# A change to a kernel

A Trainium2 kernel in raw Bass. Each change is traced through the code before it is run; then its result is given, and at the end why.

## The inputs

The reference program's inputs, by name, type and shape:

~~~text
L0_attn_x: float32 [16, 512, 128]
L0_attn_Wq: float32 [128, 128]
L0_attn_Wk: float32 [128, 128]
L0_attn_Wv: float32 [128, 128]
L0_attn_Wproj: float32 [128, 128]
L0_attn_lambda_q1: float32 [4]
L0_attn_lambda_k1: float32 [4]
L0_attn_lambda_q2: float32 [4]
L0_attn_lambda_k2: float32 [4]
L0_ffn_ln1_w: float32 [128]
L0_ffn_ln2_w: float32 [128]
L0_ffn_Wq: float32 [128, 128]
L0_ffn_Wk: float32 [128, 32]
L0_ffn_Wv: float32 [128, 32]
L0_ffn_Wo: float32 [128, 128]
L0_ffn_Wr: float32 [128, 8]
L0_ffn_Wg: float32 [8, 128, 256]
L0_ffn_Wu: float32 [8, 128, 256]
L0_ffn_Wd: float32 [8, 256, 128]
L1_attn_Wq: float32 [8, 128, 128]
L1_attn_bq: float32 [8, 128]
L1_attn_Wk: float32 [8, 128, 128]
L1_attn_bk: float32 [8, 128]
L1_attn_Wv: float32 [8, 128, 128]
L1_attn_bv: float32 [8, 128]
L1_attn_Wo: float32 [8, 128, 128]
L1_attn_bo: float32 [8, 128]
L1_attn_ln1_s: float32 [8, 128]
L1_attn_ln1_b: float32 [8, 128]
L1_attn_W1: float32 [8, 128, 512]
L1_attn_b1: float32 [8, 512]
L1_attn_W2: float32 [8, 512, 128]
L1_attn_b2: float32 [8, 128]
L1_attn_ln2_s: float32 [8, 128]
L1_attn_ln2_b: float32 [8, 128]
L1_ffn_fast_b: float32 [16, 16]
L1_ffn_w_fc: float32 [512, 128]
L1_ffn_w_proj: float32 [128, 512]
L1_ffn_u: float32 [512, 16]
L1_ffn_v: float32 [16, 128]
L1_ffn_gate: float32 []
~~~

## The kernel

This version passes the check below. Parts that the changes do not touch are left out, as marked.

~~~python
from contextlib import ExitStack
import concourse.bass as bass
from concourse import mybir
F32 = mybir.dt.float32
BF16 = mybir.dt.bfloat16
ALU = mybir.AluOpType
ACT = mybir.ActivationFunctionType
AX = mybir.AxisListType
P = 128
SEQ = 512
NT = SEQ // P
HD = 8
# ... lines 13 to 30 left out
def tile_of(T, b, t):
    return T[:, ds(NT * b + t, 1), :].rearrange("p a d -> p (a d)")
def grouped_attention(nc, C, XT, H, R, NB):
# ... lines 34 to 44 left out
    with ExitStack() as ctx:
        def sb(name, shape, dt=F32):
            return ctx.enter_context(nc.sbuf_tensor("ga_" + name, shape, dt))
# ... lines 48 to 96 left out
        one = sb("one", [P, 2, NT, E])
# ... lines 98 to 111 left out
        S = ctx.enter_context(nc.psum_tensor("ga_S", [P, 6, 512], F32))
        O = ctx.enter_context(nc.psum_tensor("ga_O", [P, 512], F32))
        M = ctx.enter_context(nc.psum_tensor("ga_M", [P, 512], F32))
# ... lines 115 to 187 left out
        def pe_program(pe):
# ... lines 189 to 221 left out
            def project_v(c):
                bank_free()
                for t in range(NT):
                    last = pe.matmul(M[:, t * 32:(t + 1) * 32], xnT[:, t * P:(t + 1) * P], wv[:, :],
                                     start=(t == 0), stop=(t == NT - 1), skip_group_check=True)
                last.then_inc(v_filled, 1)
                taken[0] = (v_taken, c + 1)
            def turn_max(c):
                bank_free()
                pe.wait_ge(shift_ready, c + 1)
                for t in range(NT):
                    last = pe.transpose(Mb[0:48, t * P:(t + 1) * P],
                                        mp[:, t, :, :, :].rearrange("p i j h -> p (i j h)"),
                                        C["identb"][:, :])
                last.then_inc(m_turned, 1)
                taken[0] = (mT_copied, c + 1)
            def turn_o(b, g):
                bank_free()
                pe.wait_ge(o_copied, 4 * b + g + 1)
                for t in range(NT):
                    last = pe.transpose(M[:, t * P:(t + 1) * P], oT[:, t * P:(t + 1) * P],
                                        C["ident"][:, :])
                last.then_inc(o_turned, 1)
                taken[0] = (o_used, 4 * b + g + 1)
            def turn_y(p):
                bank_free()
                pe.wait_ge(y_ready, p + 1)
                for t in range(NT):
                    last = pe.transpose(M[:, t * P:(t + 1) * P], y[:, t, :],
                                        C["ident"][:, :])
                last.then_inc(yT_filled, 1)
                taken[0] = (yT_copied, p + 1)
            def project_out(p):
                bank_free()
                for t in range(NT):
                    last = pe.matmul(M[:, t * P:(t + 1) * P], yT[:, t * P:(t + 1) * P], wout[:, :],
                                     start=(t == 0), stop=(t == NT - 1), skip_group_check=True)
                last.then_inc(proj_filled, 1)
                taken[0] = (sum_done, p + 1)
            def turn_h(r):
                bank_free()
                pe.wait_ge(row_ready, r + 1)
                for t in range(NT):
                    last = pe.transpose(M[:, t * P:(t + 1) * P], rows[:, r % 2, t, 0:P],
                                        C["ident"][:, :])
                last.then_inc(h_turned, 1)
                taken[0] = (h_copied, r + 1)
            def route(r):
                bank_free()
                for t in range(NT):
                    last = pe.matmul(M[:, t * E:(t + 1) * E], hT[:, t * P:(t + 1) * P], wr[:, :],
                                     start=(t == 0), stop=(t == NT - 1), skip_group_check=True)
                last.then_inc(logits_filled, 1)
                taken[0] = (logits_taken, r + 1)
            def rank(r):
                bank_free()
                pe.wait_ge(sel_ready, r + 1)
                pe.matmul(M[:, 0:NT * E], matsb[:, 0, :], sel[:, :, :], start=True, stop=False,
                          skip_group_check=True)
                for t in range(1, NT):
                    pe.matmul(M[:, t * E:NT * E], matsb[:, 1, :], sel[:, 0:NT - t, :], start=False,
                              stop=False, skip_group_check=True)
                for t in range(NT):
                    last = pe.matmul(M[:, NT * E:NT * E + E], matsb[:, 1, :], sel[:, t, :],
                                     start=False, stop=(t == NT - 1), skip_group_check=True)
                last.then_inc(ranks_filled, 1)
                taken[0] = (ranks_taken, r + 1)
            def operands(n, i, height):
# ... lines 290 to 295 stand in the diff
                    pe.wait_ge(m_loaded, 32 * (n // 8 + 1))
                max_before = u + 3 * AHEAD - 2
                if max_before <= LAST_MAX:
                    pe.wait_ge(max_taken, max_before + 1)
                else:
# ... lines 301 to 309 stand in the diff
                        bank = banks[:, i, :]
                        if part == 0:
                            o, cols, q0 = j * P, P, j * P
                        else:
                            o, cols = LATER[j]
                            o, q0 = o - 512 * part, SEQ - cols
                        last = pe.matmul(bank[:, o:o + cols], k[:, j * P:(j + 1) * P],
                                         q[:, q0:q0 + cols], start=(part > 0),
                                         stop=(part > 0 or j == 3), skip_group_check=True)
                last.then_inc(scored, 1)
            def max_scores(n, part):
                u = 3 * n + part
                if n % 8 == 0 and part == 0:
                    pe.wait_ge(q_loaded, 32 * (n // 8 + 1))
                    pe.wait_ge(k_loaded, 32 * (n // 8 + 1))
                score_before = u - 3 * AHEAD - 1
                if score_before >= 0:
                    pe.wait_ge(probs, score_before + 1)
                elif u >= 3:
# ... lines 329 to 337 stand in the diff
                        q, k = operands(n, i, KR)
                        k0, cols = (a * P, P) if part == 0 else (0, a * P)
                        last = pe.matmul(banks[:, i, o:o + cols], q[:, a * P:(a + 1) * P],
                                         k[:, k0:k0 + cols], start=(part > 0),
                                         stop=(part > 0 or a == 3), skip_group_check=True)
                last.then_inc(max_filled, 1)
            def weigh(n, rounds):
                for r in rounds:
                    j, off = r // 2, r % 2
                    for c in range(4):
                        o, cols = LATER[j] if off else (j * P, P)
                        q0 = SEQ - cols if off else j * P
                        last = pe.matmul(O[32 * c:32 * c + 32, q0:q0 + cols],
                                         V[:, (n // 4) % BUF, j, n % 4, :],
                                         PT[:, (2 * n + c // 2) % RING, c % 2, o:o + cols],
                                         start=(r == 1), stop=(r == 6), skip_group_check=True)
                return last
            pe.wait_ge(w_scaled, 1)
            pe.wait_ge(zeroed, 1)
            pe.wait_ge(ones_loaded, 32)
            for b in range(-3, NB + 2):
                p, c, c2, c3, r = b - 1, b + 1, b + 2, b + 3, b - 2
                for s in range(8):
                    n = 8 * b + s + 1
                    m = 8 * b + s + 1 + AHEAD
                    group = 4 * b + s // 2 - 1
                    attending, scanning = 0 <= n < 8 * NB, 0 <= m < 8 * NB and b > -2
                    weighing = 0 <= group < 4 * NB
                    if attending:
                        score(n, 0)
                    if s == 0 and exists(p):
                        turn_o(p, 2)
                    if s == 1 and exists(r):
                        turn_h(r)
                    if s == 2 and exists(p):
                        turn_o(p, 3)
                    if s == 3 and exists(r):
                        rank(r)
                    if s == 4 and exists(b):
                        turn_o(b, 0)
                    if s == 5 and exists(c):
                        turn_max(c)
                    if s == 6 and exists(b):
                        turn_o(b, 1)
                    if s == 7 and exists(c3):
                        project_qs(c3)
                    if scanning:
                        max_scores(m, 0)
                    if weighing and s % 2 == 0:
                        pe.wait_ge(probs, 6 * group + 6)
                        if group:
                            pe.wait_ge(o_copied, group)
                        weigh(group, EARLY[0])
                    if weighing and s % 2 == 1:
                        weigh(group, DIAG[0])
                    if attending:
                        score(n, 1)
                    if scanning:
# ... lines 396 to 414 left out
                    if scanning:
# ... lines 416 to 517 left out
        def pool_program(pool):
            def scales(c):
# ... lines 520 to 524 left out
                pool.tensor_tensor(rstd[:, 0, :], rstd[:, 0, :], C["half"][:, 0:NT], ALU.pow)
# ... lines 526 to 532 left out
                pool.tensor_tensor(rstd[:, 1, :], rstd[:, 1, :], C["half"][:, 0:NT], ALU.pow)
# ... lines 534 to 564 left out
            def make_rows(p):
# ... lines 566 to 568 left out
                pool.tensor_tensor(ss[:, :], ss[:, :], C["half"][:, 0:NT], ALU.pow)
# ... lines 570 to 574 left out
                pool.tensor_tensor(rows[:, p % 2, :, 0:P], H[:, 4 * p:4 * p + 4, :],
                                   ss[:, :].unsqueeze(2).to_broadcast([P, NT, P]), ALU.mult
# ... lines 577 to 613 left out
            for half in range(2):
                pool.wait_ge(scattered[half], 16 * 2 * NT * (NB // 2))
        def dve_program(v):
# ... lines 617 to 663 left out
            def take_max(n, part):
                u = 3 * n + part
                v.wait_ge(max_filled, u + 1)
                h = 2 * (n % 8)
                if part == 2:
                    v.tensor_reduce(bm[:, h:h + 2, 8], max_banks(u)[:, :, 0:256], AX.X, ALU.max
                                    ).then_inc(max_taken, 1)
                else:
                    v.tensor_reduce(bm[:, h:h + 2, 4 * part:4 * part + 4],
                                    max_banks(u).rearrange("p i (a n) -> p i a n", n=P), AX.X,
                                    ALU.max).then_inc(max_taken, 1)
# ... lines 675 to 699 left out
            def combine(b, g):
# ... lines 701 to 707 left out
                shares = rsum[:, :].rearrange("p (t c) -> p t c", t=NT).unsqueeze(3)
                last = v.tensor_tensor(lanes, o[:, :, 0:VD].rearrange("p (t c) d -> p t c d", t=NT),
                                       shares.to_broadcast([P, NT, 4, VD]), ALU.mult)
# ... lines 711 to 720 left out
            def choose(r):
# ... lines 722 to 735 left out
                v.tensor_tensor(one[:, :, :, :].rearrange("p j t e -> p (j t) e"),
                                C["iota8"][:, :].unsqueeze(1).to_broadcast([P, 2 * NT, E]),
                                topf[:, :, :].rearrange("p j t -> p (j t)").unsqueeze(2
                                ).to_broadcast([P, 2 * NT, E]), ALU.is_equal)
# ... lines 740 to 742 left out
            def place(r):
                v.wait_ge(ranks_filled, r + 1)
                v.tensor_tensor(pos[:, :, :], M[:, 0:NT * E].rearrange("p (t e) -> p t e", t=NT),
                                run[:, :].unsqueeze(1).to_broadcast([P, NT, E]), ALU.add)
# ... lines 747 to 757 left out
            def make_plan():
# ... lines 759 to 764 left out
                v.tensor_tensor(over[:, 0:16, :].rearrange("p k e -> p e k"),
                                n.unsqueeze(2).to_broadcast([P, E, 16]),
                                steps.unsqueeze(1).to_broadcast([P, E, 16]), ALU.is_gt)
                v.drain()
                v.tensor_reduce(tiles, over[:, 0:16, :].rearrange("p k e -> p e k"), AX.X, ALU.add)
                v.drain()
                v.tensor_tensor(over[:, 0:E, :], tiles.unsqueeze(1).to_broadcast([P, E, E]),
                                upto.rearrange("p (a e) -> p a e", a=E), ALU.mult)
                v.drain()
                v.tensor_reduce(below, over[:, 0:E, :], AX.X, ALU.add)
                v.drain()
                v.tensor_tensor(over[:, :, :], below.unsqueeze(1).to_broadcast([P, TILES, E]),
                                tile_no.unsqueeze(2).to_broadcast([P, TILES, E]), ALU.is_le)
                v.drain()
                v.tensor_reduce(plan[:, 1, :], over[:, :, :], AX.X, ALU.add)
                v.drain()
                v.tensor_tensor(over[:, :, :], over[:, :, :],
                                tiles.unsqueeze(1).to_broadcast([P, TILES, E]), ALU.mult)
                v.drain()
                v.tensor_reduce(plan[:, 0, :], over[:, :, :], AX.X, ALU.add)
                v.drain()
                v.tensor_tensor(plan[:, 0, :], tile_no, plan[:, 0, :], ALU.subtract)
                v.drain()
                v.tensor_scalar(plan[:, 0, :], plan[:, 0, :], float(SEQ), None, ALU.mult)
                v.drain()
                v.scalar_tensor_tensor(out=plan[:, 0, :], in0=plan[:, 1, :], scalar=float(REGION),
                                       in1=plan[:, 0, :], op0=ALU.mult, op1=ALU.add)
                v.drain()
                v.tensor_scalar(plan[:, 1, :], plan[:, 1, :], float(E - 1), None, ALU.min)
                v.drain()
                v.tensor_copy(R["plan"][:, :, :], plan[:, :, :]).then_inc(plan_ready, 1)
            def make_shares():
                e, w = R["share"][:, 0, :], R["share"][:, 1, :]
                v.wait_ge(gap_exp, 1)
                v.tensor_scalar(w, e, 1.0, None, ALU.add)
                v.drain()
                v.reciprocal(w, w)
                v.drain()
                v.tensor_tensor(e, e, w, ALU.mult)
                v.drain()
            measure(0)
            v.memset(mT[0:3, :], 1.0).then_inc(ones_made, 1)
            v.memset(V[:, :, :, :, :], 0.0)
            v.drain()
            v.memset(blank[:, 0:P], 0.0)
            v.memset(blank[:, P:ROW], 2.0 * NTOK)
            v.memset(V[:, :, :, :, VD:VD + 1], 1.0).then_inc(zeroed, 1)
            v.wait_ge(lead_loaded, 16 * 4)
            v.tensor_scalar(wq[:, :, :], wq[:, :, :], lnw[:, 0:1], None, ALU.mult)
            v.tensor_scalar(wk[:, :], wk[:, :], lnw[:, 0:1], None, ALU.mult)
            v.tensor_scalar(wv[:, :], wv[:, :], lnw[:, 0:1], None, ALU.mult).then_inc(w_scaled, 1)
            centre(0)
            v.wait_ge(w_loaded, 16 * 8)
            v.tensor_copy(run[:, :], first_row)
            v.tensor_copy(token[:, :], vecs[:, 88 + TILES:92 + TILES])
            v.tensor_scalar(wr[:, :], wr[:, :], ln2w[:, 0:1], None, ALU.mult)
            for b in range(-3, NB + 2):
                p, c, c2, c3, r = b - 1, b + 1, b + 2, b + 3, b - 2
# ... lines 823 to 830 stand in the diff
                        combine(p, 3)
                    if s == 3 and exists(r):
                        place(r)
                    if s == 4 and exists(b):
                        combine(b, 0)
                    if s == 6 and exists(b):
# ... lines 837 to 842 stand in the diff
                        split_q(c2)
                    if s == 0 and c2 == 0:
                        centre(1)
                    if s == 4 and exists(p):
                        add_out(p)
                    if s == 6 and exists(c3):
                        cosines(c3)
                    if s == 6 and c3 == 0:
                        measure(1)
                    if s == 7 and exists(c3):
                        rotate_k(c3)
                    if scanning:
                        take_max(m, 2)
                    if s == 0 and exists(c2):
                        split_k(c2)
                    if s == 0 and c2 == 0:
                        v.tensor_copy(matsb[:, :, :], mats[:, :, :])
                    if s == 1 and exists(r):
                        choose(r)
                    if s == 2 and 2 <= c3 < NB:
                        measure(c3)
                    if s == 3 and exists(c):
                        shift(c)
                if b == -2:
                    for m in range(AHEAD - 7):
                        for part in range(3):
                            take_max(m, part)
            make_plan()
            make_shares()
        def sp_program(sp):
            def store_q(c):
                sp.wait_ge(q_split, c + 1)
                if c >= 2:
                    sp.wait_ge(q_loaded, 32 * (c - 1))
                sp.dma_start(stq[c % 2, :, 0:3, :], partsQ[:, 0:1, :].to_broadcast([P, 3, SEQ])
                             ).then_inc(q_stored, 16)
                sp.dma_start(stq[c % 2, :, 3:5, :], partsQ[:, 1:2, :].to_broadcast([P, 2, SEQ])
                             ).then_inc(q_stored, 16)
                sp.dma_start(stq[c % 2, :, 5:6, :], partsQ[:, 2:3, :]).then_inc(q_stored, 16)
            def store_k(c):
                sp.wait_ge(k_split, c + 1)
                if c >= 2:
                    sp.wait_ge(k_loaded, 32 * (c - 1))
                sp.dma_start(stk[c % 2, :, 0:3, :], partsK[:, 0:3, :]).then_inc(k_stored, 16)
                sp.dma_start(stk[c % 2, :, 3:5, :], partsK[:, 0:2, :]).then_inc(k_stored, 16)
                sp.dma_start(stk[c % 2, :, 5:6, :], partsK[:, 0:1, :]).then_inc(k_stored, 16)
            def load_q(c):
                sp.wait_ge(q_stored, 48 * (c + 1))
                if c >= BUF:
                    sp.wait_ge(scored, 24 * (c - BUF + 1))
                for e in range(2):
                    sp.dma_start(qT[64 * e:64 * e + KR, c % BUF, :, :],
                                 stq[c % 2].rearrange("(p e d) s n -> e (d s) p n", e=2, d=HD)[e]
                                 ).then_inc(q_loaded, 16)
            def load_k(c):
                sp.wait_ge(k_stored, 48 * (c + 1))
                for e in range(2):
                    sp.dma_start(kT[64 * e:64 * e + KR, c % BUF, :, :],
# ... lines 901 to 926 left out
            for e in range(2):
                sp.dma_start(kT[64 * e + KR:64 * e + KR + 3, :, :, :].rearrange("p c g n -> p (c g) n"),
                             mT[0:3, :].unsqueeze(1).to_broadcast([3, BUF * KV, SEQ])
                             ).then_inc(ones_loaded, 16)
            sp.wait_ge(zeroed, 1)
            for k in range(SPARE):
                sp.dma_start(rows_of(xs, E * REGION + SEQ * k),
                             blank[:, :].unsqueeze(1).to_broadcast([P, NT, ROW])).then_inc(padded, 16)
# ... lines 935 to 945 left out
            for e in range(E):
                row = sp.value_load(R["pads"][0:1, e:e + 1], min_val=0, max_val=E * REGION)
                sp.dma_start(rows_of(xs, row), blank[:, :].unsqueeze(1).to_broadcast([P, NT, ROW])
                             ).then_inc(padded, 16)
            sp.wait_ge(padded, 16 * (SPARE + E))
        with nc.Block() as block:
            block.sync(sp_program)
            block.tensor(pe_program)
            block.scalar(act_program)
            block.gpsimd(pool_program)
            block.vector(dve_program)
    nc.clear_and_free_semaphores(own)
    nc.all_engine_barrier()
def diff_attention(nc, C, XT, NB):
# ... lines 960 to 964 left out
    def later(i):
# ... lines 966 to 968 left out
    with ExitStack() as ctx:
        def sb(name, shape, dt=F32):
            return ctx.enter_context(nc.sbuf_tensor("da_" + name, shape, dt))
# ... lines 972 to 1001 left out
        SX = ctx.enter_context(nc.psum_tensor("da_SX", [P, 2, 512], F32))
        SY = ctx.enter_context(nc.psum_tensor("da_SY", [P, 3, 512], F32))
        O = ctx.enter_context(nc.psum_tensor("da_O", [P, 512], F32))
        M = ctx.enter_context(nc.psum_tensor("da_M", [P, 2, 512], F32))
# ... lines 1006 to 1048 left out
        def pe_program(pe):
# ... lines 1050 to 1089 left out
            def project_v(c):
# ... lines 1091 to 1094 left out
                for t in range(NT):
                    last = pe.matmul(M[:, 0, t * P:(t + 1) * P], xnT[:, t * P:(t + 1) * P], w[:, 4, :],
                                     start=(t == 0), stop=(t == NT - 1), skip_group_check=True)
# ... lines 1098 to 1135 left out
            def project_out(p):
                pe.wait_ge(yT_copied, p + 1)
                for t in range(NT):
                    last = pe.matmul(M[:, 1, t * P:(t + 1) * P], yT[:, t * P:(t + 1) * P], wout[:, :],
                                     start=(t == 0), stop=(t == NT - 1), skip_group_check=True)
# ... lines 1141 to 1144 left out
            def score_diagonal(n):
# ... lines 1146 to 1151 left out
                for j in range(NT):
                    t = slice(j * P, (j + 1) * P)
                    pe.matmul(SX[:, 0, t], ka[:, t], qa[:, t], start=True, stop=True,
                              skip_group_check=True)
                    last = pe.matmul(SX[:, 1, t], kb[:, t], qb[:, t], start=True, stop=True,
                                     skip_group_check=True)
                last.then_inc(x_ready, 1)
            def score_later(n):
# ... lines 1160 to 1162 left out
                pe.matmul(SY[:, 1, 0:256], ka[:, P:2 * P], qa[:, 2 * P:SEQ], start=True, stop=True,
                          skip_group_check=True).then_inc(shared_half, 1)
                pe.matmul(SY[:, 2, 0:384], kb[:, 0:P], qb[:, P:SEQ], start=True, stop=True,
                          skip_group_check=True)
                pe.matmul(SY[:, 0, 0:384], ka[:, 0:P], qa[:, P:SEQ], start=True, stop=True,
                          skip_group_check=True)
                pe.matmul(SY[:, 2, 384:512], kb[:, 2 * P:3 * P], qb[:, 3 * P:SEQ], start=True,
                          stop=True, skip_group_check=True)
                pe.matmul(SY[:, 0, 384:512], ka[:, 2 * P:3 * P], qa[:, 3 * P:SEQ], start=True,
                          stop=True, skip_group_check=True)
                pe.wait_ge(shared_half, n + 1)
                pe.matmul(SY[:, 1, 256:512], kb[:, P:2 * P], qb[:, 2 * P:SEQ], start=True, stop=True,
                          skip_group_check=True).then_inc(y_scored, 1)
            def weigh(n, rounds):
                for r in rounds:
                    j, off = r // 2, r % 2
                    for c in range(4):
                        if off:
                            o, cols = later(c % 2)[j]
# ... lines 1182 to 1184 left out
                        last = pe.matmul(O[32 * c:32 * c + 32, q0:q0 + cols],
                                         V[:, (n // 4) % 2, j, 2 * (n % 4) + c % 2, :],
                                         PT[:, (2 * n + c // 2) % RING, c % 2, o:o + cols],
                                         start=(r == 1), stop=(r == 6), skip_group_check=True)
# ... lines 1189 to 1335 left out
        def pool_program(pool):
            def rsqrt_stats(c):
# ... lines 1338 to 1340 left out
                pool.tensor_tensor(rstd[:, :], rstd[:, :], C["half"][:, 0:NT], ALU.pow
# ... lines 1342 to 1350 left out
            def mask(n):
                pool.wait_ge(probs_x, n + 1)
                d = PT[:, n % RING, :, 0:512].rearrange("p i (j q) -> p i j q", j=NT)
                pool.affine_select(d, d, [[0, 2], [0, NT], [1, P]], ALU.is_ge, 0.0, base=0,
                                   channel_multiplier=-1).then_inc(masked, 1)
# ... lines 1356 to 1361 left out
            mask(0)
            for b in range(NB):
                c, c2 = b + 1, b + 2
                for m in range(8):
                    n = 8 * b + m + 1
                    if n < 8 * NB:
                        mask(n)
# ... lines 1369 to 1377 left out
        def dve_program(v):
# ... lines 1379 to 1424 left out
            def combine(b, g):
# ... lines 1426 to 1431 left out
                v.tensor_tensor(u[:, :, :, :].rearrange("p t c d -> p (t c) d"),
                                o.rearrange("p (a d) -> p a d", d=32)[:, :, 0:VD],
                                rsum[:, :, :].rearrange("p t c -> p (t c)").unsqueeze(2).to_broadcast(
# ... lines 1435 to 1511 left out
        def sp_program(sp):
# ... lines 1513 to 1515 left out
            def store_q(c):
# ... lines 1517 to 1519 left out
                sp.dma_start(stq[c % 2, :, 0:3, :], parts[:, Q, 0:1, :].to_broadcast([P, 3, SEQ])
                             ).then_inc(stored[Q], 16)
                sp.dma_start(stq[c % 2, :, 3:5, :], parts[:, Q, 1:2, :].to_broadcast([P, 2, SEQ])
# ... lines 1523 to 1531 left out
            def load(c, x, dram, T, half):
                if half == 0:
# ... lines 1534 to 1536 left out
                for e in range(2):
                    sp.dma_start(
                        T[64 * e:64 * e + KR, c % 2, 4 * half:4 * half + 4, :],
                        dram[c % 2].rearrange("(p e d) s n -> e (d s) p n", e=2, d=HD)[e][
                            :, 4 * half:4 * half + 4, :]
                    ).then_inc(loaded[x][half], 16)
# ... lines 1543 to 1547 left out
            for i in range(4):
                sp.dma_start(lam[:, i, :], C["lam_dram"][i].unsqueeze(0).to_broadcast([P, 4])
# ... lines 1550 to 1560 left out
        with nc.Block() as block:
            block.sync(sp_program)
            block.tensor(pe_program)
            block.scalar(act_program)
            block.gpsimd(pool_program)
            block.vector(dve_program)
# ... lines 1567 to 1578 left out
def expert_tiles(nc, C, R):
# ... lines 1580 to 1584 left out
    with ExitStack() as ctx:
        def sb(name, shape, dt=F32):
            return ctx.enter_context(nc.sbuf_tensor("moe_" + name, shape, dt))
        def ps(name, shape, dt=F32):
            return ctx.enter_context(nc.psum_tensor("moe_" + name, shape, dt))
# ... lines 1590 to 1601 left out
        D = ps("D", [P, 2, 512])
# ... lines 1603 to 1615 left out
        def pe_program(pe):
# ... lines 1617 to 1633 left out
            def down(j):
# ... lines 1635 to 1637 left out
                for t in range(NT):
                    for f in range(FC):
                        last = pe.matmul(D[:, j % 2, t * P:(t + 1) * P],
# ... lines 1641 to 1643 left out
                                         skip_group_check=True)
# ... lines 1645 to 1726 left out
        with nc.Block() as block:
            block.sync(sp_program)
            block.tensor(pe_program)
            block.scalar(act_program)
            block.gpsimd(pool_program)
            block.vector(dve_program)
    nc.clear_and_free_semaphores(own)
    nc.all_engine_barrier()
def collect(nc, C, XT, H, XC, R, NB):
    GR = 4
    own = []
    with ExitStack() as ctx:
        def sb(name, shape, dt=F32):
            return ctx.enter_context(nc.sbuf_tensor("tc_" + name, shape, dt))
# ... lines 1741 to 1750 left out
        M = ctx.enter_context(nc.psum_tensor("tc_M", [P, 2, 512], F32))
# ... lines 1752 to 1796 left out
        def pool_program(pool):
            def scale_first(b):
                pool.wait_ge(loaded[b % GR], 32 * (b // GR + 1))
                pool.tensor_tensor(g[:, b % GR, 0, :, :], g[:, b % GR, 0, :, :],
                                   R["share"][:, 1, NT * b:NT * b + NT].unsqueeze(2
                                   ).to_broadcast([P, NT, P]), ALU.mult).then_inc(first_scaled, 1)
            def scales(b):
# ... lines 1804 to 1808 left out
                pool.tensor_tensor(rstd[:, b % 2, :], rstd[:, b % 2, :], C["half"][:, 0:NT], ALU.pow)
# ... lines 1810 to 1855 left out
        with nc.Block() as block:
            block.sync(sp_program)
            block.tensor(pe_program)
            block.scalar(act_program)
            block.gpsimd(pool_program)
            block.vector(dve_program)
    nc.clear_and_free_semaphores(own)
    nc.all_engine_barrier()
def ternary_weights(nc, C, ctx):
    def sb(name, shape):
        return ctx.enter_context(nc.sbuf_tensor("ff_" + name, shape, F32))
    W = {"wfc": sb("wfc", [P, 4, P]), "wpr": sb("wpr", [P, 512]), "uT": sb("uT", [16, 512]),
# ... lines 1868 to 1871 left out
    return W, C["sems"].enter_context(nc.semaphore("ff_w_loaded"))
def load_ternary_weights(sp, C, W, w_loaded):
# ... lines 1874 to 1878 left out
    sp.dma_start(W["gate"][:, :], C["gate_dram"].to_broadcast([P, 1])).then_inc(w_loaded, 16)
def ternary_stage(nc, C, XT, XC, W, NB):
# ... lines 1881 to 1884 left out
    with ExitStack() as ctx:
        def sb(name, shape, dt=F32):
            return ctx.enter_context(nc.sbuf_tensor("ff_" + name, shape, dt))
        def ps(name, shape, dt=F32):
            return ctx.enter_context(nc.psum_tensor("ff_" + name, shape, dt))
        def sem(name):
            return C["sems"].enter_context(nc.semaphore("ff_" + name))
# ... lines 1892 to 1918 left out
        def pe_program(pe):
# ... lines 1920 to 1941 left out
            def down(b):
# ... lines 1943 to 1946 left out
                for t in range(NT):
                    for k in range(KC):
                        last = pe.matmul(Y[:, b % 2, t * P:(t + 1) * P],
                                         r2[:, b % 2, k, t * P:(t + 1) * P], wprT[:, k, :],
                                         start=(t == 0 and k == 0), stop=(k == KC - 1),
                                         skip_group_check=True)
# ... lines 1953 to 1983 left out
        def pool_program(pool):
            def rsqrt_stats(c):
# ... lines 1986 to 1989 left out
                pool.tensor_tensor(rstd[:, c % 2, :], rstd[:, c % 2, :], C["half"][:, 0:NT],
# ... lines 1991 to 2053 left out
        with nc.Block() as block:
            @block.sync
# ... lines 2056 to 2062 left out
            block.tensor(pe_program)
            block.scalar(act_program)
            block.gpsimd(pool_program)
            block.vector(dve_program)
BQ, BK, BV, BO, S1, B1, FB2, S2, B2, FB1, BQ1, BK1 = 0, 1, 2, 3, 4, 5, 6, 7, 8, 9, 13, 14
NPRM = 15
def linear_blocks(nc, C, XC, NBLK, NB):
# ... lines 2070 to 2073 left out
    with ExitStack() as ctx:
        def sb(name, shape, dt=F32):
            return ctx.enter_context(nc.sbuf_tensor("lb_" + name, shape, dt))
        def ps(name, shape, dt=F32):
            return ctx.enter_context(nc.psum_tensor("lb_" + name, shape, dt))
        def sem(name):
            return C["sems"].enter_context(nc.semaphore("lb_" + name))
# ... lines 2081 to 2187 left out
        def pe_program(pe):
# ... lines 2189 to 2280 left out
            def ternary(k):
# ... lines 2282 to 2286 left out
                if k == 1:
                    pe.wait_ge(fv_copied, 1)
                    pe.wait_ge(fk_ready, NG)
                    for t in range(KC):
                        last = pe.matmul(K[:, t * P:(t + 1) * P], W["uT"][:, t * P:(t + 1) * P],
                                         W["fv"][:, :], start=(t == 0), stop=(t == KC - 1),
                                         skip_group_check=True)
# ... lines 2294 to 2381 left out
        def pool_program(pool):
            def rsqrt_stats(i, ready, mv, out, done):
                pool.wait_ge(ready, i + 1)
                pool.tensor_tensor(out[:, :], mv[:, :, 1], eps[:, 0:1].to_broadcast([P, NT]), ALU.add)
                pool.drain()
                pool.tensor_tensor(out[:, :], out[:, :], C["half"][:, 0:NT], ALU.pow
# ... lines 2388 to 2426 left out
        def dve_program(v):
# ... lines 2428 to 2501 left out
            def ternary(k):
# ... lines 2503 to 2515 left out
                if k == 1:
                    v.tensor_tensor(ti, w, rcp[:, 0:KC].unsqueeze(2).to_broadcast([P, KC, P]),
# ... lines 2518 to 2525 left out
                if k == 2:
# ... lines 2527 to 2530 left out
                    v.drain()
                    v.tensor_tensor(w, ti, scl[:, 0:KC].unsqueeze(2).to_broadcast([P, KC, P]),
                                    ALU.mult)
                    v.drain()
                    v.wait_ge(low_filled, 1)
                    v.scalar_tensor_tensor(out=w.rearrange("p k n -> p (k n)"), in0=K[:, :],
                                           scalar=W["gate"][:, 0:1],
                                           in1=w.rearrange("p k n -> p (k n)"), op0=ALU.mult,
                                           op1=ALU.add).then_inc(wfc_ready, 1)
            steps(v, part, ternary)
        with nc.Block() as block:
            @block.sync
            def _(sp):
                sp.dma_start(prm[:, 0:BQ1, 0:NBLK], C["prm_dram"]).then_inc(prm_loaded, 16)
                def load(k, used):
                    if used:
                        sp.wait_ge(v_filled, NB * k)
                    sp.dma_start(wqkv[:, :, :], C["bqkv_dram"][k].rearrange(
                        "p (c n) -> p c n", c=3)).then_inc(wqkv_loaded, 16)
                    if used:
                        sp.wait_ge(o_filled, NB * k)
                    sp.dma_start(wo[:, :], C["bwo_dram"][k]).then_inc(wo_loaded, 16)
                    if used:
                        sp.wait_ge(h_filled, KC * NB * k)
                    sp.dma_start(w1[:, :, :], C["bw1_dram"][k].rearrange(
                        "p (c n) -> p c n", c=KC)).then_inc(w1_loaded, 16)
                    if used:
                        sp.wait_ge(ff_filled, KC * NB * k)
                    sp.dma_start(w2[:, :, :], C["bw2_dram"][k].rearrange(
                        "(c p) n -> p c n", p=P)).then_inc(w2_loaded, 16)
                load(0, False)
                load_ternary_weights(sp, C, C["ff_weights"], C["ff_loaded"])
                for k in range(1, NBLK):
                    load(k, True)
            block.tensor(pe_program)
            block.scalar(act_program)
            block.gpsimd(pool_program)
            block.vector(dve_program)
def layer_stack_kernel(nc, C):
    NB, NBLK = C["x_dram"].shape[0], C["bqkv_dram"].shape[0]
    NTILES = NB * NT
    with ExitStack() as sems, ExitStack() as ctx:
        def sb(name, shape, dt=F32):
            return ctx.enter_context(nc.sbuf_tensor(name, shape, dt))
        C = dict(C, sems=sems)
        XT = sb("XT", [P, NTILES, P])
        ident = sb("ident", [P, P])
        identb = sb("identb", [P, P], BF16)
        half = sb("half", [P, NT])
        rms_eps = sb("rms_eps", [P, 1])
        ln_eps = sb("ln_eps", [P, NT])
        iota8 = sb("iota8", [P, 8])
        R = {"slot": sb("slot", [P, 2, 2, NT], mybir.dt.uint32),
             "share": sb("share", [P, 2, NTILES]),
             "plan": sb("plan", [P, 2, TILES], mybir.dt.int32),
             "pads": sb("pads", [P, E], mybir.dt.int32),
             "xs": nc.dram_tensor("moe_xs", (E * REGION + SPARE * SEQ, ROW), F32, kind="Internal").ap(),
             "ys": nc.dram_tensor("moe_ys", (2 * NTOK, P), F32, kind="Internal").ap()}
        C = dict(C, ident=ident, identb=identb, half=half, ln_eps=ln_eps, rms_eps=rms_eps, iota8=iota8)
# ... lines 2590 to 2603 stand in the diff
                    v.memset(half[:, :], -0.5)
                    v.memset(ln_eps[:, :], LN_EPS)
# ... lines 2606 to 2615 stand in the diff
            expert_tiles(nc, C, R)
            W, ff_loaded = ternary_weights(nc, C, actx)
            C = dict(C, ff_weights=W, ff_loaded=ff_loaded)
            with nc.sbuf_tensor("XC", [P, NB, SEQ], F32) as XC:
                collect(nc, C, XT, H, XC, R, NB)
                linear_blocks(nc, C, XC, NBLK, NB)
                ternary_stage(nc, C, XT, XC, W, NB)
def kernel(**inputs):
    import numpy as np
    import concourse.bacc as bacc
    from concourse.bass_utils import run_bass_kernel_spmd
    i = {k: np.ascontiguousarray(v) for k, v in inputs.items()}
    B, T, D = i["L0_attn_x"].shape
    f = np.float32
    inv = (1.0 / f(10000.0) ** (np.arange(0, HD, 2, dtype=f) / f(HD))).astype(f)
    ang = np.outer(np.arange(T, dtype=f), inv).astype(f)
    c, s = np.cos(ang).astype(f), np.sin(ang).astype(f)
    other_half = np.arange(P) ^ 4
    in_turn = (16 * np.arange(8).reshape(2, 4).T.reshape(-1, 1) + np.arange(16)).reshape(-1)
    wq, wk = i["L0_attn_Wq"].T[:, in_turn], i["L0_attn_Wk"].T[:, in_turn]
# ... lines 2636 to 2642 stand in the diff
    prm = np.concatenate([columns(n, 1) for n in
                          ("bq", "bk", "bv", "bo", "ln1_s", "ln1_b", "b2", "ln2_s", "ln2_b")]
                         + [columns("b1", 4)], 1)
    arrays = {
        "x": i["L0_attn_x"],
        "ident": np.eye(P, dtype=f),
        "iota8": np.tile(np.arange(8, dtype=f), (P, 1)),
        "masks": masks,
        "lam": np.stack([i["L0_attn_lambda_" + n] for n in ("q1", "k1", "q2", "k2")]),
        "a_w": np.stack([wq, wq[:, other_half], wk, wk[:, other_half], i["L0_attn_Wv"].T], 1),
        "a_rope": np.stack([by_head(np.concatenate([c, c], 1)), by_head(np.concatenate([s, -s], 1))], 1),
        "heads": np.kron(np.eye(P // HD, dtype=f), np.ones((HD, HD), f)),
        "a_wout": i["L0_attn_Wproj"].T,
        "g_wq": np.stack([i["L0_ffn_Wq"], i["L0_ffn_Wq"][:, other_half]], 1),
        "g_wk": np.concatenate([i["L0_ffn_Wk"], i["L0_ffn_Wk"][:, other_half[:32]]], 1),
        "g_wv": i["L0_ffn_Wv"],
        "g_rope": np.stack([by_head(np.concatenate([c, c], 1)), by_head(np.concatenate([-s, s], 1))], 1),
        "k_rope": np.concatenate([by_head(np.concatenate([c, c], 1))[:32],
                                  by_head(np.concatenate([-s, s], 1))[:32]], 0),
        "pair_sum": np.tile(np.eye(32, dtype=f), (2, 1)),
        "g_wout": i["L0_ffn_Wo"],
        "ln1w": i["L0_ffn_ln1_w"].reshape(P, 1),
        "ln2w": i["L0_ffn_ln2_w"].reshape(P, 1),
        "wr": i["L0_ffn_Wr"],
        "route_mats": np.stack([np.triu(np.ones((P, P), f), 1), np.ones((P, P), f)], 1),
        "route_vecs": np.concatenate([np.tile(np.concatenate(
            [REGION * np.arange(E), SEQ * np.arange(16), np.arange(TILES),
             np.tril(np.ones((E, E))).reshape(-1)]), (P, 1)),
            np.arange(P)[:, None] + P * np.arange(NT)[None, :]], 1).astype(f),
        "experts": np.stack([i["L0_ffn_Wg"], i["L0_ffn_Wu"],
                             i["L0_ffn_Wd"].reshape(8, 2, P, P).transpose(0, 2, 1, 3).reshape(8, P, 256)], 2),
        "prm": prm,
        "bqkv": np.concatenate([i["L1_attn_" + n] for n in ("Wq", "Wk", "Wv")], 2),
        "bwo": i["L1_attn_Wo"],
        "bw1": i["L1_attn_W1"],
        "bw2": i["L1_attn_W2"],
        "wfc": i["L1_ffn_w_fc"].reshape(4, P, P).transpose(1, 0, 2),
        "wpr": i["L1_ffn_w_proj"],
        "uT": i["L1_ffn_u"].T,
        "fbT": i["L1_ffn_fast_b"].T,
        "v": i["L1_ffn_v"],
        "gate": i["L1_ffn_gate"].reshape(1, 1),
    }
    nc = bacc.Bacc("TRN2", target_bir_lowering=False, num_devices=1)
    C, feed = {"lambda_init": 0.8 - 0.6 * float(np.exp(-0.3))}, {}
    for name, a in arrays.items():
        a = np.ascontiguousarray(a)
        feed[name + "_dram"] = a
        C[name + "_dram"] = nc.dram_tensor(name + "_dram", a.shape, F32,
                                           kind="ExternalInput").ap()
    C["out_dram"] = nc.dram_tensor("out_dram", (B, T, D), F32, kind="ExternalOutput").ap()
    layer_stack_kernel(nc, C)
    r = run_bass_kernel_spmd(nc, [feed], core_ids=[0])
    return r.results[0]["out_dram"]
~~~

## The check

Each version is built for the chip and then run in the instruction-level simulator with its race detector on. The run must end, and the outputs must be finite and agree with the reference within bounds. A version can fail by a data race, a semaphore race, a deadlock, NaN or inf, wrong values, a read of memory that it has not written, or a refusal by the build. The simulator fills memory that was never written with NaN and refuses most reads of bytes that still belong to an earlier tile.

## Change 1, to the kernel above

~~~diff
--- before.py
+++ after.py
@@ -290,6 +290,15 @@
                 pair, buf = n % 8, (n // 8) % BUF
                 r = slice(64 * i, 64 * i + height)
                 return qT[r, buf, pair, :], kT[r, buf, pair // 2, :]
+            def mask(banks, turned):
+                for half in range(2):
+                    for i in range(2):
+                        r = slice(64 * i, 64 * i + 64)
+                        pe.matmul(banks[:, i, :].rearrange("p (a n) -> p a n", a=NT)[
+                                      :, :, 64 * half:64 * half + 64],
+                                  C["half_masks"][r, turned, half, :],
+                                  C["identb"][r, r].unsqueeze(1).to_broadcast([64, NT, 64]),
+                                  start=(half == 0), stop=False, skip_group_check=True)
             def score(n, part):
                 u = 3 * n + part
                 if n % 8 == 0 and part == 0:
@@ -301,9 +310,7 @@
                     pe.wait_ge(probs, u - 2)
                 banks = score_banks(u)
                 if part == 0:
-                    for i in range(2):
-                        pe.matmul(banks[:, i, :], C["identb"][:, :], C["maskT"][:, :],
-                                  start=True, stop=False, skip_group_check=True)
+                    mask(banks, 1)
                 for j in ((0, 1, 2, 3), (0, 2), (1,))[part]:
                     for i in range(2):
                         q, k = operands(n, i, KR + 3)
@@ -329,9 +336,7 @@
                     pe.wait_ge(max_taken, u - 2)
                 banks = max_banks(u)
                 if part == 0:
-                    for i in range(2):
-                        pe.matmul(banks[:, i, :], C["identb"][:, :], C["maskQ"][:, :], start=True,
-                                  stop=False, skip_group_check=True)
+                    mask(banks, 0)
                 for a, o in ((0, 0), (1, P), (2, 2 * P), (3, 3 * P)) if part == 0 else (
                         (3, 0), (1, 3 * P)) if part == 1 else ((2, 0),):
                     for i in range(2):
@@ -823,8 +828,6 @@
                 for s in range(8):
                     m = 8 * b + s + 1 + AHEAD
                     scanning = 0 <= m < 8 * NB and b > -2
-                    if scanning:
-                        take_max(m, 0)
                     if s == 0 and exists(p):
                         combine(p, 2)
                     if s == 2 and exists(p):
@@ -837,6 +840,8 @@
                         combine(b, 1)
                     if s == 7 and exists(c3):
                         sines(c3)
+                    if scanning:
+                        take_max(m, 0)
                     if scanning:
                         take_max(m, 1)
                     if s == 0 and exists(c2):
@@ -2590,14 +2595,13 @@
         const_loaded = ctx.enter_context(nc.semaphore("const_loaded"))
         masks_loaded = ctx.enter_context(nc.semaphore("masks_loaded"))
         with ExitStack() as actx:
-            maskT = actx.enter_context(nc.sbuf_tensor("maskT", [P, 512], BF16))
-            maskQ = actx.enter_context(nc.sbuf_tensor("maskQ", [P, 512], BF16))
-            with nc.sbuf_tensor("masks", [P, 2, P], F32) as masks, nc.Block() as block:
+            half_masks = actx.enter_context(nc.sbuf_tensor("half_masks", [P, 2, 2, P], BF16))
+            with nc.sbuf_tensor("masks", [P, 2, 2, P], F32) as masks, nc.Block() as block:
                 @block.sync
                 def _(sp):
                     sp.dma_start(ident[:, :], C["ident_dram"]).then_inc(const_loaded, 16)
                     sp.dma_start(iota8[:, :], C["iota8_dram"]).then_inc(const_loaded, 16)
-                    sp.dma_start(masks[:, :, :], C["masks_dram"]).then_inc(const_loaded, 16)
+                    sp.dma_start(masks[:, :, :, :], C["masks_dram"]).then_inc(const_loaded, 16)
                     sp.wait_ge(const_loaded, 48)
                 @block.vector
                 def _(v):
@@ -2606,10 +2610,8 @@
                     v.memset(rms_eps[:, :], 2.0 ** -23)
                     v.wait_ge(const_loaded, 48)
                     v.tensor_copy(identb[:, :], ident[:, :])
-                    for i, m in enumerate((maskT, maskQ)):
-                        v.tensor_copy(m[:, :].rearrange("p (a n) -> p a n", a=NT),
-                                      masks[:, i:i + 1, :].to_broadcast([P, NT, P]))
-            A = dict(C, maskT=maskT, maskQ=maskQ)
+                    v.tensor_copy(half_masks[:, :, :, :], masks[:, :, :, :])
+            A = dict(C, half_masks=half_masks)
             diff_attention(nc, A, XT, NB)
             H = actx.enter_context(nc.sbuf_tensor("H", [P, NTILES, P], F32))
             grouped_attention(nc, A, XT, H, R, NB)
@@ -2636,7 +2638,8 @@
     def by_head(a):
         return np.tile(a.T, (P // HD, 1))
     later = np.where(np.arange(P)[:, None] > np.arange(P)[None, :], f(BIG), f(0))
-    masks = np.stack([later, later.T], 1)
+    masks = np.tile(np.stack([later, later.T], 1).reshape(2, 64, 2, P).transpose(1, 2, 0, 3),
+                    (2, 1, 1, 1))
     def columns(name, n):
         a = i["L1_attn_" + name]
         return a.reshape(a.shape[0], n, P).transpose(2, 1, 0)
~~~

### Trace

1. The hunks, in order.
 - Hunk 1 adds `mask(banks, turned)` to grouped attention's `pe_program`: four matmuls with K = 64 into the two PSUM banks of a pair, from `half_masks` and `identb`.
 - Hunk 2: `score` part 0 calls `mask(banks, 1)` in place of two K = 128 matmuls on `maskT`.
 - Hunk 3: `max_scores` part 0 calls `mask(banks, 0)` in place of the `maskQ` pair.
 - Hunks 4 and 5: on the vector queue, `take_max(m, 0)` moves from the top of a step to just before `take_max(m, 1)`. It touches `max_filled`, `max_taken` and `bm`.
 - Hunks 6 and 7: one `half_masks` [P, 2, 2, P] bf16 replaces two [P, 512] bf16 tensors. `masks` becomes [P, 2, 2, P] fp32, with its load and copy.
 - Hunk 8: the host array `masks` is rearranged to match.

2. Does the new matmul give the old mask? A matmul computes `lhsT.T @ rhs`. Here `lhsT` is `half_masks[r, turned, half, :]`, shape [64, 128], and `rhs` is `identb[r, r]` repeated four times, shape [64, 4, 64]. Both have the same 64 partitions, and `identb[r, r]` is a 64 by 64 identity for either i. So output row x, column 128a + 64·half + n, is `half_masks[64i + n, turned, half, x]`.
 On the host, `np.stack([later, later.T], 1)` is indexed [p, t, x]. `reshape(2, 64, 2, P)` gives [h, n, t, x] with p = 64h + n, and `transpose(1, 2, 0, 3)` gives [n, t, h, x]. The tile by 2 repeats n on partitions 64 to 127.
 With `turned` = 1 the entry is later.T[64h + n, x] = later[x, 64h + n], which is what `maskT` held at row x, column 64h + n. With `turned` = 0 it is later[64h + n, x] = later.T[x, 64h + n], the old `maskQ`. Sample for `turned` = 1: x = 100, column 70 has h = 1, n = 6, and later[100, 70] = BIG as before. Each output is one product with 1 plus zeros, so the value is the same bf16 BIG. The values match.

3. Do the accumulation bits survive two halves in one bank? The order is (half 0, i 0) `start=True` in bank 0, (half 0, i 1) `start=True` in bank 1, then (half 1, i 0) and (half 1, i 1) without start. Per the Trainium skill's PSUM page, the first clears the bits of the whole 2 KiB bank and sets only the columns it addresses, also for a strided output. Half 0 therefore sets columns 0–63, 128–191, 256–319 and 384–447. Half 1 finds clear bits on the other 256 columns and overwrites them. After that all 512 bits are set, and the score matmuls, `start=(part > 0)` = False for part 0, add onto the mask. Had start been true for half 1, half 0's bits would be lost, but `start=(half == 0)` excludes that.

4. Can row tiles collide in a bank? K = 64 at partition 0 or 64 is a row tile, and two row tiles of one tiling mode writing one bank and quadrant at once is an error. In `mask`, bank i is written only from partitions 64i on. The score matmuls use `r = slice(64 * i, 64 * i + height)` for the same `banks[:, i, :]`, so bank i always sees row group i. The removed mask used all 128 rows; no matmul into the pair now mixes row groups. Concurrent tiles i = 0 and i = 1 go to different banks. This closes on the row slice.

5. Are operands legal? The stationary operand is 64 partitions by 128 columns and the moving one has 4·64 = 256 columns. The output covers 256 fp32 positions inside one 2 KiB bank, with free steps 128 and 1. Both inputs are bf16 in SBUF and start at the same partition. A zero step sits only in a free dimension. `rank` already passes a 3-D moving operand; a 3-D output view is new, but its dimensions equal those of `rhs`. Partition steps stay in dim 0. No rule is broken.

6. Who writes `half_masks` before PE reads it? The load is `sp.dma_start(masks[:, :, :, :], C["masks_dram"])`, the third increment of `const_loaded`. The vector queue does `v.wait_ge(const_loaded, 48)`, the full total of three loads, and then copies all 512 elements per partition into `half_masks`. The reads happen in grouped attention, after that block and all of `diff_attention`. `A = dict(C, half_masks=half_masks)` goes to it under the name that `mask` uses. Does any printed line still read `maskT` or `maskQ`? The printed scores of `diff_attention` start fresh with no mask matmul, and its `mask(n)` is an `affine_select`. Its omitted lines cannot be checked. Persistent space drops from 2048 to 1024 bytes per partition, and the temporary grows from 1024 to 2048 before the larger stages allocate.

7. Do the bank waits still precede the mask writes? Both calls stand after the wait branches and after `banks = ...`, where the old matmuls stood. The four matmuls sit before `last.then_inc`, so `scored` and `max_filled` still come from the last score matmul of the part. TensorE completes matmuls in program order, so that increment covers the masks as well.

8. Does the vector move make a cycle? Take a step with m = n + AHEAD. PE issues `score(n, 0)`, then one M-bank job, then `max_scores(m, 0)`. The vector queue formerly took max 0 and then ran `combine`, `place` or `sines`; now these run first.
 - s = 0: `turn_o(p, 2)` precedes `max_scores(m, 0)` on PE, and `combine(p, 2)` uses that turn.
 - s = 3: `rank(r)` precedes it, and `place(r)` waits `ranks_filled`.
 - s = 4 and 6: `turn_o(b, 0)` and `turn_o(b, 1)`, used by `combine(b, 0)` and `combine(b, 1)`.
 - s = 7: `project_qs(c3)`, used by `sines(c3)`.
 So the new consumer order follows PE's producer order. What must PE have first? `score(n, 0)` has max_before = 3n + 3·AHEAD − 2 = 3m − 2, part 1 of head m − 1, taken in the previous step. `score(n, 1)` needs 3m − 1, part 2 of m − 1, also taken earlier. `score(n, 2)` needs 3m, part 0 of m, and by then the M job of this step is already issued. No wait for `take_max(m, 0)` stands ahead of what the moved consumers need. At tail steps where m is out of range `scanning` is false and nothing moves.

9. Does the order of takes or of `bm` break? `max_taken` counts 3m, 3m + 1, 3m + 2 in sequence before and after, so each threshold still names the same take. Takes 0 and 1 now may be adjacent, but they write `bm` columns 0–3 and 4–7, disjoint. Was the old `take_max` separating a write and a dependent read? At step ends `choose`, `measure` or `shift` now meets the next step's first job: `choose` (s = 1) meets `combine(p, 3)`, `measure` (s = 2) meets `place`, `shift` (s = 3) meets `combine(b, 0)`. By the printed lines `combine` works on turned outputs and `rsum`, and `place` on M, `run` and `pos`. None is seen to read what its new neighbour writes, though the bodies are partly omitted. For `bm`, `shift` reads it, `v.drain()` follows those reads inside `shift`, and the next overwrite is still later on the same queue.

10. Weighing: values, bits, row groups, load order and queue order all close. The riskiest new access is the half-1 write without start. It is closed by `start=(half == 0)` with the whole-bank clear and by the same `r` for masks and scores. What remains is the unseen text, such as another reader of `maskT` or the builder's view of a 3-D output. The forecast is that the version passes.

Verdict before the run: it passes the check (chance of passing: 88 in 100).

### Result

The version passed the check. It also gave the right result on a Trainium2 chip.

## Why change 1 passed

A near version failed with a data race:

~~~text
PsumBankConflict: PSUM bank conflict (core 0): PE WRITE(ga_S) and the earlier PE WRITE(ga_S) both use PSUM bank 2, partitions 0-31, and nothing orders them: the earlier instruction is PE instruction #4212 and engine PE is only synchronized with PE instructions through #4210. PSUM collision: two Tensor Engine matmuls from different row tiles (stationary operands at SBUF partitions 0 and 64, tiling mode 64x128) write the same PSUM bank quadrant (partitions 0-127 and 0-127) without ordering. The PE array runs different row tiles of one tiling mode concurrently; on trn2 this is NRT error 1004 (PSUM_COLLISION) at 4 or more fp32 columns per matmul and silently wrong sums at 1-2 columns.
[cut]
~~~

From that version to this one (the hunks that bear on the fault; 5 others are left out):

~~~diff
--- before.py
+++ after.py
@@ -292,10 +292,12 @@
                 return qT[r, buf, pair, :], kT[r, buf, pair // 2, :]
             def mask(banks, turned):
-                for i, half in ((0, 0), (1, 1), (0, 1), (1, 0)):
-                    r = slice(64 * half, 64 * half + 64)
-                    pe.matmul(banks[:, i, :].rearrange("p (a n) -> p a n", a=NT)[:, :, r],
-                              turned[r, 0:P],
-                              C["identb"][r, r].unsqueeze(1).to_broadcast([64, NT, 64]),
-                              start=(i == half), stop=False, skip_group_check=True)
+                for half in range(2):
+                    for i in range(2):
+                        r = slice(64 * i, 64 * i + 64)
+                        pe.matmul(banks[:, i, :].rearrange("p (a n) -> p a n", a=NT)[
+                                      :, :, 64 * half:64 * half + 64],
+                                  C["half_masks"][r, turned, half, :],
+                                  C["identb"][r, r].unsqueeze(1).to_broadcast([64, NT, 64]),
+                                  start=(half == 0), stop=False, skip_group_check=True)
             def score(n, part):
                 u = 3 * n + part
~~~

The place where this could most easily have broken is the PSUM bank shared by the two mask halves. With K = 64 the stationary operand starts at SBUF partition 0 or 64, so each matmul is a row tile. The Trainium skill's PSUM page states that two unordered TensorE writes from different row tiles of one tiling mode into one bank and quadrant collide, and the message states the same rule.

The line that keeps it right is `r = slice(64 * i, 64 * i + 64)`: the row tile follows the bank index i. Bank `banks[:, i, :]` gets both halves from partitions 64i on, and the score matmuls into it use `slice(64 * i, 64 * i + height)`. The host array makes this possible, since the `np.tile(..., (2, 1, 1, 1))` puts both halves on both partition groups.

The near version used `r = slice(64 * half, 64 * half + 64)`, so each bank received one half from partition 0 and the other from partition 64. The message names two such writes to `ga_S`, bank 2, with stationary operands at partitions 0 and 64. That the pair is #4212 and a mask or score matmul after it is likely, since the message calls #4212 the earlier one; the message does not name the source lines. The older full-mask matmul spanned all 128 rows.

`start=(half == 0)` keeps the second half from clearing the first half's bits.

The trace in hindsight. Step 4 decided it: bank i is written only by row group i, from masks and scores alike. The recounts hold: 2048 to 1024 bytes kept, 1024 to 2048 temporary, 256 columns per mask matmul, and `max_before` = 3m − 2 for part 0. Step 3's order of starts agrees with the loop. Step 6 rested on left-out lines of `diff_attention` for other readers of `maskT`, and step 9 on partly omitted bodies of `combine`, `place`, `shift` and `measure`; the pass settles both doubts for the simulator's schedule, and the right result on the chip agrees. The 3-D output view is accepted by the build.

To carry over. When a full-height TensorE matmul is split into K = 64 pieces, check for each PSUM bank quadrant that every matmul of that tiling mode into it, including the ones that accumulate later, has its stationary operand on the same row group, or that a TensorE wait or an explicit drain orders the writes from different row groups.
